# A change to a kernel

A Trainium2 kernel in raw Bass. Each change is traced through the code before it is run; then its result is given, and at the end why.

## The inputs

The reference program's inputs, by name, type and shape:

~~~text
dense_ctx: float32 [2048, 16]
ids: int32 [2048, 16]
tbl_0: float32 [1000, 256]
tbl_1: float32 [1250, 256]
tbl_2: float32 [1000, 256]
tbl_3: float32 [12500, 256]
tbl_4: float32 [1000, 256]
tbl_5: float32 [1250, 256]
tbl_6: float32 [1250, 256]
tbl_7: float32 [12500, 256]
tbl_8: float32 [1000, 256]
tbl_9: float32 [12500, 256]
tbl_10: float32 [12500, 256]
tbl_11: float32 [12500, 256]
tbl_12: float32 [1250, 256]
tbl_13: float32 [1250, 256]
tbl_14: float32 [12500, 256]
tbl_15: float32 [1250, 256]
W_top1: float32 [64, 512]
b_top1: float32 [512]
W_top2: float32 [512, 256]
b_top2: float32 [256]
W_top3: float32 [256, 1]
L0_rec_Ws: float32 [3, 16, 256]
L0_rec_bs: float32 [3, 16]
~~~

## The kernel

This version passes the check below. Parts that the changes do not touch are left out, as marked.

~~~python
from contextlib import ExitStack
import numpy as np
import concourse.bass as bass
from concourse import mybir
F32 = mybir.dt.float32
I32 = mybir.dt.int32
U32 = mybir.dt.uint32
ALU = mybir.AluOpType
ACT = mybir.ActivationFunctionType
P = 128
NF = 16
E = 256
HALVES = 2
NL = 3
NQ = 4
QF = NF // NQ
GROUPS = 4
GR = P // GROUPS
BANK = 512
BLOCK = QF * QF * P
UNITS = ((1, 0), (2, 0), (2, 1), (3, 0), (3, 1), (3, 2))
NU = len(UNITS)
PARTS = ("u0", "u1", "u2", "sq", "u3", "u4", "u5", "i0", "i1")
PAIRS = (("u0", "u1"), ("u2", "sq"), ("u3", "u4"), ("u5",), ("i0", "i1"))
LAST_PARTS = ("u0", "u1", "u2", "sq", "u3", "i0", "u4", "i1", "u5")
LAST_PAIRS = (("u0", "u1"), ("u2", "sq"), ("u3", "u4"), ("i0", "i1"), ("u5",))
NPARTS, NPAIRS = len(PARTS), len(PAIRS)
TILES = NQ * HALVES
TBANK = {(0, 0): 2, (0, 1): 2, (1, 0): 2, (1, 1): 0, (2, 0): 1, (2, 1): 2, (3, 0): 0, (3, 1): 1}
TFORMER = {(0, 0): (2, 1), (0, 1): (0, 0), (1, 0): (0, 1), (1, 1): (3, 0),
           (2, 0): (3, 1), (2, 1): (1, 0), (3, 0): (1, 1), (3, 1): (2, 0)}
FIRST_TBANK = TBANK | {(0, 0): 0, (0, 1): 1}
FIRST_TFORMER = {(1, 1): (0, 0), (2, 0): (0, 1), (2, 1): (1, 0), (3, 0): (1, 1), (3, 1): (2, 0)}
FIRST_READ = (1, 0)
WARM = {"first": 28, "second": 22, "last": 14, "tail": 10, "end": 8}
PROD_RING = 3
INTRA = 6
VECTOR_INNER = (1,)
PIECES = 2
OP = NF // PIECES
SLICES = {1: 5, 2: 6}
TURN = ("feat", "mlp_a", "mlp_b", "yt", "mlp_c")
MLP_SLOTS = ("mlp_a", "mlp_b", "mlp_c")
MLP_GROUP = 4
MLP_STEPS = 7
TAIL_GROUPS = (3, 1)
LAST_OP = 4
TAIL_MOVERS = (("scalar",) * 6 + ("vector",),
               ("scalar", "vector", "scalar", "vector", "scalar", "vector", "scalar"))
VECTOR_SUMS = {(2, 1): 4, (2, 2): 8, (1, 1): 7, (1, 2): 6}
def build(nc, tables, ids, w0t, w12t, bias0, bias12, dense, w1, b1, w2, b2, w3,
          identity, sel0, fold, y_out):
    NB = ids.shape[1] // NF
    H1, H2 = w1.shape[1], w2.shape[2]
    M1, M2 = H1 // P, H2 // P
    KH = w1.shape[0]
    ND = dense.shape[0]
    NT = NB // MLP_GROUP - 1
    LAST = NB - 1
    MC = MLP_GROUP * P
    with ExitStack() as ctx:
        def sb(name, shape, dt=F32):
            return ctx.enter_context(nc.sbuf_tensor(name, shape, dt))
        def ps(name, shape):
            return ctx.enter_context(nc.psum_tensor(name, shape, F32))
        def sem(name):
            return ctx.enter_context(nc.semaphore(name))
        x_rows = sb("x_rows", [P, 2, NF, E])
        xt = sb("xt", [P, 2, HALVES, NF, P])
        sq = sb("sq", [P, HALVES, NF * P])
        prod = sb("prod", [P, PROD_RING, HALVES, BLOCK])
# ... lines 72 to 74 left out
        yt_sb = sb("yt_sb", [P, QF, P])
        z_all = sb("z_all", [P, 2, NL, NF])
        y_last = sb("y_last", [P, QF, GROUPS, 2, LAST_OP])
        outer = sb("outer", [P, PIECES, OP, NF * NF])
        feat = sb("feat", [KH, NB * P])
# ... lines 80 to 96 left out
        t_ps = ps("t_ps", [P, 3, QF, P])
        z_ps = ps("z_ps", [P, 2, BANK])
        y_ps = ps("y_ps", [P, QF, GROUPS, 2, NF])
        turn_ps = ps("turn_ps", [P, BANK])
        zs_ps = ps("zs_ps", [P, BANK])
# ... lines 102 to 108 left out
        copied = sem("copied")
        squared = sem("squared")
        multiplied = sem("multiplied")
# ... lines 112 to 124 left out
        y_copied = sem("y_copied")
# ... lines 126 to 131 left out
        turn_moved = sem("turn_moved")
# ... lines 133 to 135 left out
        SETUP_LOADS = 6
        MLP_LOADS = 6
        GATHER = 16 * QF
        block = ctx.enter_context(nc.Block())
        def tile(b, q, half):
            return TILES * b + HALVES * q + half
        def pairs_of(b):
            return LAST_PAIRS if b == LAST else PAIRS
        def part(b, name):
            return NPARTS * b + (LAST_PARTS if b == LAST else PARTS).index(name)
        def tbank(b, q, half):
            return (FIRST_TBANK if b == 0 else TBANK)[q, half]
        def copies(b, q, half):
            return tile(b, q, 1 - half if (b, q) == (0, FIRST_READ[0]) else half) + 1
        def weights_of(names):
            return 1 if "sq" in names else 3 - len(names) if len(names) == 1 else 0
        def pair_no(b, k):
            return NPAIRS * b + k
        def product(b, u, half):
            return HALVES * (NU * b + u) + half
        def last_unit():
            return x_rows[:, (LAST - 1) % 2, :, :].rearrange("p (h f) e -> p h (f e)", h=HALVES)
        def unit_part(m):
            return part(m // NU, f"u{m % NU}")
        def vector_sums(b, layer):
            return VECTOR_SUMS.get((NB - b, layer), 0)
        def z_count(b, layer):
            n = 2 * NF * b + NF * layer
            return n - vector_count(b, layer)
        def vector_count(b, layer):
            return sum(n for (back, at), n in VECTOR_SUMS.items() if (NB - back, at) <= (b, layer))
        def slices(b, layer):
            return SLICES[layer] if (b, layer) < (LAST - 1, 2) else 0
        def slice_count(b, layer):
            return sum(slices(back, at) for back in range(b + 1) for at in (1, 2) if (back, at) <= (b, layer))
        def op(b):
            return LAST_OP if b == LAST else OP
        def vector_channels(b):
            return NF - LAST_OP if b == LAST else NF
        def piece(b, layer, o):
            return 2 * PIECES * b + vector_channels(b) // op(b) * (layer - 1) + o // op(b)
        def mlp_slot(frame, kind):
            t, at = divmod(frame - MLP_GROUP - 1, MLP_GROUP)
            s = MLP_SLOTS.index(kind)
            if t < 0 or frame > LAST:
                return None
# ... lines 182 to 186 left out
            if frame == LAST:
                return t, M1 + s, range(M1)
            return t, M1 + at - 2, range(M1 // 2 * s, M1 // 2 * (s + 1))
        def ends_step(frame, kind):
            at = mlp_slot(frame, kind)
            return at is not None and at[2].stop in (1, M2 if at[1] == M1 + M2 else M1)
        def has_turn(frame, kind):
            if kind == "feat":
                return 0 <= frame - 2 < NB
            if kind in MLP_SLOTS:
                return ends_step(frame, kind)
            return frame < NB
        def turn(frame, kind):
            before = sum(has_turn(f, k) for f in range(frame) for k in TURN)
            return before + sum(has_turn(frame, k) for k in TURN[:TURN.index(kind)])
        def mlp_turn(t, i):
            for frame in range(NB):
                for kind in MLP_SLOTS:
                    if ends_step(frame, kind) and mlp_slot(frame, kind)[:2] == (t, i):
                        return turn(frame, kind)
        def tail_moves(g, i, engine):
            return sum(TAIL_MOVERS[at // MLP_STEPS][at % MLP_STEPS] == engine for at in range(MLP_STEPS * g + i))
        def wait_tail_moved(waiter, g, i):
            engine = TAIL_MOVERS[g][i]
            moved = {"scalar": tail_moved, "vector": vector_moved}[engine]
            waiter.wait_ge(moved, tail_moves(g, i + 1, engine))
        def tail_bank(g, i):
            lo, hi = tail_columns(g)
            n = hi - lo
            if i == M1 + M2:
                at = 0 if g == 0 else MC - n
                return t_ps[0:1, 2, :, :].rearrange("p f s -> p (f s)")[:, at:at + n]
            if g == 0 and i < 3:
                return t_ps[:, i, :, :].rearrange("p f s -> p (f s)")[:, 0:n]
            if g == 0:
                return (z_ps[:, 0, 0:n], z_ps[:, 1, 0:n], zs_ps[:, 0:n])[i - 3]
            if i < 2:
                return t_ps[:, i, :, :].rearrange("p f s -> p (f s)")[:, 0:n]
            return (z_ps[:, 0, 0:n], z_ps[:, 1, 0:n], zs_ps[:, 0:n], turn_ps[:, 0:n])[i - 2]
        def tail_columns(g):
            first = sum(TAIL_GROUPS[:g]) * P
            return first, first + TAIL_GROUPS[g] * P
        @block.sync
        def _(sp):
# ... lines 231 to 240 left out
            sp.wait_ge(gathered[0][NQ - 1], GATHER)
            sp.dma_start(feat[KH - ND:KH, :], dense).then_inc(mlp_loaded, 16)
            sp.dma_start(w1_sb[:, :], w1).then_inc(mlp_loaded, 16)
            sp.dma_start(b1_sb[:, :], b1).then_inc(mlp_loaded, 16)
# ... lines 245 to 247 left out
            for t in range(NT):
                sp.wait_ge(turn_moved, mlp_turn(t, MLP_STEPS - 1) + 1)
                sp.dma_start(y_out[:, t * MC:(t + 1) * MC], y_row[:, :]).then_inc(stored, 16)
            for g in range(len(TAIL_GROUPS)):
# ... lines 252 to 256 left out
        def _(pool):
            def gather(b, first, last):
                if not b < NB:
                    return
                par = b % 2
                for f in range(first, last):
                    if b >= 2 and (f == first or f % QF == 0):
                        pool.wait_ge(transposed, tile(b - 2, f // QF, 1) + 1)
                    pool.indirect_dma_start(
                        out=x_rows[:, par, f, :], out_offset=None, in_=tables[f],
                        in_offset=bass.IndirectOffsetOnAxis(ap=ids_sb[:, NF * b + f:NF * b + f + 1].bitcast(U32), axis=0),
                    ).then_inc(gathered[par][f // QF], 16)
            def inner_pairs(b, pair, apart):
                pool.wait_ge(copied, tile(b, 2 * pair + 1, 1) + 1)
                pool.wait_ge(contracted, part(b - 1, f"i{pair}") + 1)
                x = xt[:, b % 2, :, 2 * pair * QF:(2 * pair + 2) * QF, :].rearrange("p h (q i) s -> p h q (i s)", i=QF)
                q = 1 if pair == 0 and b in VECTOR_INNER else 0
                for d in apart:
                    at = sum(QF - nearer for nearer in range(1, d)) * P
                    n = (QF - d) * P
                    pool.tensor_tensor(intra[:, pair, :, q:, at:at + n], x[:, :, q:, 0:n],
                                       x[:, :, q:, d * P:d * P + n], ALU.mult).then_inc(intra_done, 1)
            def multiply_last_unit(half):
                q, r = UNITS[NU - 1]
                pool.wait_ge(copied, tile(LAST, q, half) + 1)
                pool.wait_ge(transposed, tile(LAST - 1, NQ - 1, 1) + 1)
                pool.tensor_tensor(
                    last_unit()[:, half, :].rearrange("p (f g s) -> p f g s", f=QF, g=QF),
                    xt[:, LAST % 2, half, q * QF:(q + 1) * QF, :].unsqueeze(2).to_broadcast([P, QF, QF, P]),
                    xt[:, LAST % 2, half, r * QF:(r + 1) * QF, :].unsqueeze(1).to_broadcast([P, QF, QF, P]),
                    ALU.mult).then_inc(pool_multiplied, 1)
            def outer_last(layer):
                if layer == 1:
                    pool.wait_ge(y_copied, 1)
                    pool.wait_ge(z0_moved, NB)
                pool.wait_ge(z_ready, z_count(LAST, layer - 1))
                pool.wait_ge(vector_summed, vector_count(LAST, layer - 1))
                o = NF - LAST_OP
                y = y_last[:, :, :, layer - 1, :].rearrange("p f c o -> p o (f c)")
                pool.tensor_tensor(
                    outer[:, o // OP, o % OP:o % OP + LAST_OP, :].rearrange("p o (g f) -> p o g f", g=NF),
                    y.unsqueeze(2).to_broadcast([P, LAST_OP, NF, NF]),
                    z_all[:, LAST % 2, layer - 1, :].unsqueeze(1).unsqueeze(3).to_broadcast([P, LAST_OP, NF, NF]),
                    ALU.mult).then_inc(pool_outer, 1)
            pool.wait_ge(ids_first, 16)
            gather(0, 0, 2 * QF)
            gather(0, 2 * QF, 3 * QF)
            pool.wait_ge(transposed, tile(0, 1, 1) + 1)
            gather(0, 3 * QF, NF)
            pool.wait_ge(transposed, tile(0, 2, 1) + 1)
            pool.wait_ge(ids_loaded, 16)
            gather(1, 0, QF)
            pool.wait_ge(transposed, tile(0, 3, 0) + 1)
            gather(1, QF, 2 * QF)
            pool.wait_ge(transposed, tile(0, 3, 1) + 1)
            gather(1, 2 * QF, 3 * QF)
            pool.wait_ge(contracted, part(0, "u2") + 1)
            gather(1, 3 * QF, NF)
            pool.wait_ge(transposed, tile(1, 0, 1) + 1)
            gather(2, 0, QF)
            for b in range(1, NB):
                inner_pairs(b, 0, (1,))
                gather(b + 1, 4, 7)
                inner_pairs(b, 0, (2,))
                gather(b + 1, 7, 10)
                inner_pairs(b, 0, (3,))
                gather(b + 1, 10, 12)
                inner_pairs(b, 1, (1,))
                gather(b + 1, 12, 15)
                inner_pairs(b, 1, (2,))
                gather(b + 1, 15, NF)
                gather(b + 2, 0, 2)
                inner_pairs(b, 1, (3,))
                gather(b + 2, 2, 4)
            multiply_last_unit(0)
            multiply_last_unit(1)
            outer_last(1)
            outer_last(2)
        @block.vector
        def _(dve):
            def multiply(b, u):
                q, r = UNITS[u]
                par = b % 2
                m = NU * b + u
                for half in range(HALVES):
                    if (b, q, half) == (0, *FIRST_READ):
                        dve.wait_ge(transposed, tile(b, q, half) + 1)
                    else:
                        dve.wait_ge(copied, copies(b, q, half))
                    if half == 0 and m >= PROD_RING:
                        dve.wait_ge(contracted, unit_part(m - PROD_RING) + 1)
                    dve.tensor_tensor(
                        prod[:, m % PROD_RING, half, :].rearrange("p (f g s) -> p f g s", f=QF, g=QF),
                        t_ps[:, tbank(b, q, half), :, :].unsqueeze(2).to_broadcast([P, QF, QF, P]),
                        xt[:, par, half, r * QF:(r + 1) * QF, :].unsqueeze(1).to_broadcast([P, QF, QF, P]),
                        ALU.mult).then_inc(multiplied, 1)
            def inner_pairs_first(q):
                dve.wait_ge(copied, tile(0, q, 1) + 1)
                x = xt[:, 0, :, q * QF:(q + 1) * QF, :].rearrange("p h i s -> p h (i s)")
                at = 0
                for d in (1, 2, 3):
                    n = (QF - d) * P
                    dve.tensor_tensor(intra[:, q // 2, :, q % 2, at:at + n], x[:, :, 0:n], x[:, :, d * P:d * P + n],
                                      ALU.mult).then_inc(intra_first, 1)
                    at += n
            def inner_pairs_shared(b):
                if b not in VECTOR_INNER:
                    return
                dve.wait_ge(copied, tile(b, 0, 1) + 1)
                dve.wait_ge(contracted, part(b - 1, "i0") + 1)
                x = xt[:, b % 2, :, 0:QF, :].rearrange("p h i s -> p h (i s)")
                at = 0
                for d in (1, 2, 3):
                    n = (QF - d) * P
                    dve.tensor_tensor(intra[:, 0, :, 0, at:at + n], x[:, :, 0:n], x[:, :, d * P:d * P + n],
                                      ALU.mult).then_inc(intra_shared, 1)
                    at += n
            def outer_piece(b, layer, o):
# ... lines 375 to 378 left out
                if m < NF:
                    dve.wait_ge(sliced, slice_count(b, layer))
                else:
                    if layer == 1:
                        dve.wait_ge(z0_moved, b + 1)
                        dve.wait_ge(y_turned, b + 1)
                        if b == LAST:
                            dve.wait_ge(y_copied, 1)
                    dve.wait_ge(z_ready, z_count(b, layer - 1))
                    dve.wait_ge(vector_summed, vector_count(b, layer - 1))
                y = y_ps[:, :, :, layer - 1, o:o + n].rearrange("p f c o -> p o (f c)")
                dve.tensor_tensor(
                    outer[:, o // OP, o % OP:o % OP + n, :].rearrange("p o (g f) -> p o g f", g=NF)[:, :, 0:m, :],
                    y.unsqueeze(2).to_broadcast([P, n, m, NF]),
                    z_all[:, b % 2, layer - 1, 0:m].unsqueeze(1).unsqueeze(3).to_broadcast([P, n, m, NF]),
                    ALU.mult).then_inc(outer_done, 1)
            def outer_pieces(b, layer):
                for o in range(0, vector_channels(b), op(b)):
                    outer_piece(b, layer, o)
            def vector_sum(b, layer, first, last):
                dve.wait_ge(zeroed, 1)
                for o in range(first, last):
                    if o < vector_channels(b):
                        dve.wait_ge(outer_done, piece(b, layer, o) + 1)
                    else:
                        dve.wait_ge(pool_outer, layer)
                    dve.scalar_tensor_tensor(
                        outer[:, o // OP, o % OP, :], outer[:, o // OP, o % OP, :],
                        bias12_sb[:, layer - 1, o:o + 1], zeros[:, :], ALU.add, ALU.max,
                        accum_out=z_all[:, b % 2, layer, o:o + 1]).then_inc(vector_summed, 1)
            def tail_vector_move(g, i):
                lo, hi = tail_columns(g)
                src = tail_bank(g, i)
                dve.wait_ge(tail_ready, MLP_STEPS * g + i + 1)
                if i == M1 + M2:
                    dve.wait_ge(stored, 16 * NT)
                    dve.tensor_copy(y_row[:, lo:hi], src).then_inc(vector_moved, 1)
                    return
                out, bias = (h1[:, i, lo:hi], b1_sb[:, i:i + 1]) if i < M1 else (h2[:, i - M1, lo:hi], b2_sb[:, i - M1:i - M1 + 1])
                dve.tensor_scalar(out, src, bias, 0.0, ALU.add, ALU.max).then_inc(vector_moved, 1)
            dve.memset(zeros[:, :], 0.0).then_inc(zeroed, 1)
            for frame in range(LAST):
# ... lines 421 to 432 left out
                multiply(b, 4)
                multiply(b, 5)
                if b == 0:
                    inner_pairs_first(3)
                inner_pairs_shared(b)
                outer_pieces(b - 1, 2)
            multiply(LAST, 0)
            multiply(LAST, 1)
            multiply(LAST, 2)
            multiply(LAST, 3)
            outer_pieces(LAST - 1, 1)
            multiply(LAST, 4)
            vector_sum(LAST - 1, 1, 12, 16)
            outer_pieces(LAST - 1, 2)
            vector_sum(LAST - 1, 2, 8, 16)
            outer_pieces(LAST, 1)
            vector_sum(LAST, 1, 9, 16)
            outer_pieces(LAST, 2)
            vector_sum(LAST, 2, 10, 16)
            tail_vector_move(0, 6)
            tail_vector_move(1, 1)
            tail_vector_move(1, 3)
            tail_vector_move(1, 5)
        @block.scalar
        def _(act):
            def copy_tile(b, q, half):
                if not b < NB:
                    return
                act.wait_ge(transposed, tile(b, q, half) + 1)
                if (b, q, half) == (0, *FIRST_READ):
                    act.wait_ge(multiplied, product(b, 0, half) + 1)
                if (q, half) == (0, 0) and b >= 2:
                    act.wait_ge(multiplied, product(b - 1, 0, 0))
                    act.wait_ge(turn_ready, turn(b - 2, "yt") + 1)
                    if b == 2:
                        act.wait_ge(intra_first, 3 * NQ)
                    else:
                        act.wait_ge(intra_done, INTRA * (b - 2))
                    if b - 2 in VECTOR_INNER:
                        act.wait_ge(intra_shared, 3 * (VECTOR_INNER.index(b - 2) + 1))
                act.activation(xt[:, b % 2, half, q * QF:(q + 1) * QF, :], t_ps[:, tbank(b, q, half), :, :],
                               ACT.Copy).then_inc(copied, 1)
            def square(b, half):
                if half == 0:
                    act.wait_ge(copied, tile(b, 3, 1) + 1)
                    if b > 0:
                        act.wait_ge(contracted, part(b - 1, "sq") + 1)
                act.activation(sq[:, half, :], xt[:, b % 2, half, :, :].rearrange("p f s -> p (f s)"),
                               ACT.Square).then_inc(squared, 1)
            def rectify(b, k):
                if not 0 <= b < NB:
                    return
                m = pair_no(b, k)
                act.wait_ge(contracted, part(b, pairs_of(b)[k][-1]) + 1)
                if m >= 2:
                    act.wait_ge(summed, m - 1)
                n = INTRA * 2 // GROUPS * P if pairs_of(b)[k][0] == "i0" else BANK
                act.activation(relu0[:, m % 2, 0:n], z_ps[:, m % 2, 0:n], ACT.Relu,
                               bias=bias0_sb[:, :]).then_inc(rectified, 1)
            def move_zs(b):
                if not 0 <= b < NB:
                    return
                act.wait_ge(summed, pair_no(b, NPAIRS - 1) + 1)
                act.activation(zs_sb[:, :], zs_ps[:, 0:P], ACT.Copy).then_inc(zs_moved, 1)
            def move_z0(b):
                if not 0 <= b < NB:
                    return
                act.wait_ge(folded, b + 1)
                act.activation(z_all[:, b % 2, 0, :], zs_ps[:, P:P + NF], ACT.Copy).then_inc(z0_moved, 1)
            def move_yt(b):
                if not b < NB:
                    return
                act.wait_ge(turn_ready, turn(b, "yt") + 1)
                act.activation(yt_sb[:, :, :].rearrange("p f s -> p (f s)"), turn_ps[:, :],
                               ACT.Copy).then_inc(turn_moved, 1)
            def slice_outer(b, layer):
                if b < 0 or slices(b, layer) == 0:
                    return
                if layer == 1:
                    act.wait_ge(z0_moved, b + 1)
                    act.wait_ge(y_turned, b + 1)
                if layer == 2 or b > 0:
                    act.wait_ge(z_ready, z_count(b, layer - 1))
                y = y_ps[:, :, :, layer - 1, :].rearrange("p f c o -> p o (f c)")
                out = outer[:, :, :, :].rearrange("p k i (g f) -> p (k i) g f", g=NF)
                for g in range(NF - slices(b, layer), NF):
                    act.activation(out[:, :, g, :], y, ACT.Copy,
                                   scale=z_all[:, b % 2, layer - 1, g:g + 1]).then_inc(sliced, 1)
            def sum_outer(b, layer, first, last):
                if not 0 <= b < NB:
                    return
                for o in range(first, min(last, NF - vector_sums(b, layer))):
                    if o == first or o % op(b) == 0:
                        act.wait_ge(outer_done, piece(b, layer, o) + 1)
                    act.activation(outer[:, o // OP, o % OP, :], outer[:, o // OP, o % OP, :], ACT.Relu,
                                   bias=bias12_sb[:, layer - 1, o:o + 1],
                                   accum_out=z_all[:, b % 2, layer, o:o + 1]).then_inc(z_ready, 1)
            def move_feat(b):
                if not 0 <= b < NB:
                    return
                act.wait_ge(turn_ready, turn(b + 2, "feat") + 1)
                act.activation(feat[0:NL * NF, b * P:(b + 1) * P], turn_ps[0:NL * NF, 0:P],
                               ACT.Copy).then_inc(turn_moved, 1)
            def copy_y_last():
                act.wait_ge(y_turned, NB)
                act.activation(y_last[:, :, :, :, :], y_ps[:, :, :, :, NF - LAST_OP:NF], ACT.Copy).then_inc(y_copied, 1)
            def mlp_move(t, i):
                act.wait_ge(turn_ready, mlp_turn(t, i) + 1)
                if t == 0 and i == 0:
                    act.wait_ge(mlp_loaded, 16 * MLP_LOADS)
                if i < M1:
                    act.activation(h1[:, i, :], turn_ps[:, :], ACT.Relu,
                                   bias=b1_sb[:, i:i + 1]).then_inc(turn_moved, 1)
                elif i < M1 + M2:
                    act.activation(h2[:, i - M1, :], turn_ps[:, :], ACT.Relu,
                                   bias=b2_sb[:, i - M1:i - M1 + 1]).then_inc(turn_moved, 1)
                else:
                    if t > 0:
                        act.wait_ge(stored, 16 * t)
                    act.activation(y_row[:, :], turn_ps[0:1, :], ACT.Copy).then_inc(turn_moved, 1)
            def tail_move(g, i):
                lo, hi = tail_columns(g)
                src = tail_bank(g, i)
                act.wait_ge(tail_ready, MLP_STEPS * g + i + 1)
                if i < M1:
                    act.activation(h1[:, i, lo:hi], src, ACT.Relu,
                                   bias=b1_sb[:, i:i + 1]).then_inc(tail_moved, 1)
                elif i < M1 + M2:
                    act.activation(h2[:, i - M1, lo:hi], src, ACT.Relu,
                                   bias=b2_sb[:, i - M1:i - M1 + 1]).then_inc(tail_moved, 1)
                else:
                    act.activation(y_row[:, lo:hi], src, ACT.Copy).then_inc(tail_moved, 1)
            def mlp_in(frame, kind):
                if ends_step(frame, kind):
                    mlp_move(*mlp_slot(frame, kind)[:2])
# ... lines 568 to 607 left out
            rectify(LAST - 1, 4)
            sum_outer(LAST - 2, 2, 12, 16)
            copy_tile(LAST, 3, 0)
            move_zs(LAST - 1)
            move_feat(LAST - 2)
            rectify(LAST, 0)
            copy_tile(LAST, 3, 1)
            move_z0(LAST - 1)
            square(LAST, 0)
            square(LAST, 1)
            slice_outer(LAST - 1, 1)
            mlp_in(LAST, "mlp_a")
            rectify(LAST, 1)
            sum_outer(LAST - 1, 1, 0, 4)
            sum_outer(LAST - 1, 1, 4, 8)
            sum_outer(LAST - 1, 1, 8, 12)
            mlp_in(LAST, "mlp_b")
            rectify(LAST, 2)
            rectify(LAST, 3)
            sum_outer(LAST - 1, 1, 12, 16)
            sum_outer(LAST - 1, 2, 0, 4)
            rectify(LAST, 4)
            move_yt(LAST)
            move_zs(LAST)
            sum_outer(LAST - 1, 2, 4, 8)
            copy_y_last()
            move_z0(LAST)
            mlp_in(LAST, "mlp_c")
            move_feat(LAST - 1)
            sum_outer(LAST, 1, 0, 2)
            sum_outer(LAST, 1, 2, 4)
            sum_outer(LAST, 1, 4, 6)
            sum_outer(LAST, 1, 6, 8)
            tail_move(0, 0)
            sum_outer(LAST, 1, 8, 10)
            tail_move(0, 1)
            tail_move(0, 2)
            tail_move(0, 3)
            sum_outer(LAST, 2, 0, 2)
            sum_outer(LAST, 2, 2, 4)
            sum_outer(LAST, 2, 4, 6)
            sum_outer(LAST, 2, 6, 8)
            sum_outer(LAST, 2, 8, 10)
            tail_move(0, 4)
            tail_move(0, 5)
            move_feat(LAST)
            tail_move(1, 0)
            tail_move(1, 2)
# ... lines 656 to 658 left out
        def _(pe):
            def transpose_tile(b, q, half):
                if not b < NB:
                    return
                par = b % 2
                if half == 0:
                    pe.wait_ge(gathered[par][q], GATHER * (b // 2 + 1))
                fq, fhalf = FIRST_TFORMER.get((q, half), (NQ, 0)) if b == 0 else TFORMER[q, half]
                fb = b if (fq, fhalf) < (q, half) else b - 1
                if fb >= 0:
                    pe.wait_ge(copied, copies(fb, fq, fhalf))
                    if fq > 0:
                        pe.wait_ge(multiplied, product(fb, UNITS.index((fq, fq - 1)), fhalf) + 1)
                for i in range(QF):
                    mm = pe.transpose(t_ps[:, tbank(b, q, half), i, :],
                                      x_rows[:, par, q * QF + i, half * P:(half + 1) * P], ident[:, :])
                mm.then_inc(transposed, 1)
            def contract(b, name):
                if not 0 <= b < NB:
                    return
                pairs = pairs_of(b)
                k = next(i for i, names in enumerate(pairs) if name in names)
                slot = pairs[k].index(name)
                m = pair_no(b, k)
                if slot == 0 and m >= 2:
                    pe.wait_ge(rectified, m - 1)
                if name[0] == "i":
                    pair = int(name[1])
                    if b == 0:
                        pe.wait_ge(intra_first, 3 * 2 * (pair + 1))
                    else:
                        pe.wait_ge(intra_done, INTRA * (b - 1) + 3 * (pair + 1))
                    if pair == 0 and b in VECTOR_INNER:
                        pe.wait_ge(intra_shared, 3 * (VECTOR_INNER.index(b) + 1))
                    src = intra[:, pair, :, :, :].rearrange("p h q n -> p h (q n)")
                elif name == "sq":
                    pe.wait_ge(squared, HALVES * (b + 1))
                    src = sq
                elif (b, name) == (LAST, f"u{NU - 1}"):
                    pe.wait_ge(pool_multiplied, 1)
                    src = last_unit()
                else:
                    u = int(name[1])
                    pe.wait_ge(multiplied, product(b, u, 1) + 1)
                    src = prod[:, (NU * b + u) % PROD_RING, :, :]
                n = src.shape[2] // GROUPS
                for half in range(HALVES):
                    if half == 1 and (b, name) == (LAST, f"u{NU - 1}"):
                        pe.wait_ge(pool_multiplied, HALVES)
                    for j in range(GROUPS):
                        mm = pe.matmul(z_ps[j * GR:(j + 1) * GR, m % 2, 0:n], w0_sb[:, half, slot, :],
                                       src[:, half, j * n:(j + 1) * n],
                                       start=(slot == 0 and half == 0),
                                       stop=(slot == len(pairs[k]) - 1 and half == HALVES - 1))
                mm.then_inc(contracted, 1)
            def sum_pairs(b, k):
                if not 0 <= b < NB:
                    return
                m = pair_no(b, k)
                pe.wait_ge(rectified, m + 1)
                if k == 0 and b > 0:
                    pe.wait_ge(z0_moved, b)
                n = INTRA * 2 // GROUPS if pairs_of(b)[k][0] == "i0" else GROUPS
                for c in range(n):
                    mm = pe.matmul(zs_ps[c * GR:(c + 1) * GR, 0:P], sel0_sb[:, weights_of(pairs_of(b)[k]), :],
                                   relu0[:, m % 2, c * P:(c + 1) * P],
                                   start=(k == 0), stop=(k == NPAIRS - 1), skip_group_check=True)
                mm.then_inc(summed, 1)
            def fold_z0(b):
                if not 0 <= b < NB:
                    return
                pe.wait_ge(zs_moved, b + 1)
                pe.matmul(zs_ps[:, P:P + NF], zs_sb[:, :], fold_sb[:, :], start=True, stop=True).then_inc(folded, 1)
            def form_yt(b):
                if not b < NB:
                    return
                pe.wait_ge(turn_moved, turn(b, "yt"))
                pe.wait_ge(copied, tile(b, 3, 1) + 1)
                for half in range(HALVES):
                    for c in range(GROUPS):
                        mm = pe.matmul(turn_ps[c * GR:(c + 1) * GR, :], w12_sb[:, half, :],
                                       xt[:, b % 2, half, c * QF:(c + 1) * QF, :],
                                       start=(half == 0), stop=(half == HALVES - 1))
                mm.then_inc(turn_ready, 1)
            def turn_y(b):
                if not 0 <= b < NB:
                    return
                pe.wait_ge(turn_moved, turn(b, "yt") + 1)
                if b > 0:
                    pe.wait_ge(outer_done, piece(b - 1, 2, NF - 1) + 1)
                for f in range(QF):
                    mm = pe.transpose(y_ps[:, f, :, :, :].rearrange("p c l o -> p (c l o)"), yt_sb[:, f, :],
                                      ident[:, :])
                mm.then_inc(y_turned, 1)
            def form_feat(b):
                if not 0 <= b < NB:
                    return
                pe.wait_ge(turn_moved, turn(b + 2, "feat"))
                pe.wait_ge(z_ready, z_count(b, 2))
                if vector_sums(b, 2) > 0:
                    pe.wait_ge(vector_summed, vector_count(b, 2))
                pe.transpose(turn_ps[0:NL * NF, 0:P], z_all[:, b % 2, :, :].rearrange("p l o -> p (l o)"),
                             ident[:, :]).then_inc(turn_ready, 1)
            def mlp(t, i, ks):
                pe.wait_ge(turn_moved, mlp_turn(t, i))
                if t == 0 and i == 0:
                    pe.wait_ge(mlp_loaded, 16 * MLP_LOADS)
                if i < M1:
                    mm = pe.matmul(turn_ps[:, :], w1_sb[:, i * P:(i + 1) * P], feat[:, t * MC:(t + 1) * MC],
                                   start=True, stop=True)
                elif i < M1 + M2:
                    for k in ks:
                        mm = pe.matmul(turn_ps[:, :], w2_sb[:, k, (i - M1) * P:(i - M1 + 1) * P], h1[:, k, :],
                                       start=(k == 0), stop=(k == M1 - 1))
                else:
                    for k in range(M2):
                        mm = pe.matmul(turn_ps[0:1, :], w3_sb[:, k:k + 1], h2[:, k, :],
                                       start=(k == 0), stop=(k == M2 - 1))
                if i in (M1, M1 + 1) and ks.stop < M1:
                    return
                mm.then_inc(turn_ready, 1)
            def tail_h1(g, i):
                lo, hi = tail_columns(g)
                if i == 0:
                    pe.wait_ge(turn_moved, turn(LAST + 1 + g, "feat") + 1)
                if g == 0 and i == 0:
                    pe.wait_ge(multiplied, product(LAST, NU - 1, 0))
                    pe.wait_ge(rectified, pair_no(LAST, NPAIRS - 1) + 1)
                if g == 1 and i == M1 - 1:
                    wait_tail_moved(pe, 0, M1)
                pe.matmul(tail_bank(g, i), w1_sb[:, i * P:(i + 1) * P], feat[:, NT * MC + lo:NT * MC + hi],
                          start=True, stop=True).then_inc(tail_ready, 1)
            def tail_h2(g, k):
                lo, hi = tail_columns(g)
                wait_tail_moved(pe, g, k)
                if k == 0:
                    if g == 0:
                        pe.wait_ge(z0_moved, LAST + 1)
                    else:
                        wait_tail_moved(pe, 0, M1 + 1)
                for m in range(M2):
                    mm = pe.matmul(tail_bank(g, M1 + m), w2_sb[:, k, m * P:(m + 1) * P], h1[:, k, lo:hi],
                                   start=(k == 0), stop=(k == M1 - 1))
                    if k == M1 - 1:
                        mm.then_inc(tail_ready, 1)
            def tail_y(g):
                lo, hi = tail_columns(g)
                for k in range(M2):
                    wait_tail_moved(pe, g, M1 + k)
                    mm = pe.matmul(tail_bank(g, M1 + M2), w3_sb[:, k:k + 1], h2[:, k, lo:hi],
                                   start=(k == 0), stop=(k == M2 - 1))
                mm.then_inc(tail_ready, 1)
            def mlp_in(frame, kind):
                at = mlp_slot(frame, kind)
                if at is not None:
                    mlp(*at)
            def keep_warm(when):
                out = t_ps[:, 0, 0, :] if when == "last" else turn_ps[:, 0:P] if when == "end" else zs_ps[:, 0:P]
                for _ in range(WARM[when]):
                    pe.transpose(out, ident[:, :], ident[:, :])
            pe.wait_ge(ident_loaded, 16)
            keep_warm("first")
            transpose_tile(0, 0, 0)
            transpose_tile(0, 0, 1)
            keep_warm("second")
            transpose_tile(0, 1, 0)
            transpose_tile(0, 1, 1)
# ... lines 826 to 860 left out
            transpose_tile(LAST, 3, 0)
            contract(LAST - 1, "i1")
            contract(LAST, "u0")
            sum_pairs(LAST - 1, 4)
            contract(LAST, "u1")
            form_feat(LAST - 2)
            fold_z0(LAST - 1)
            transpose_tile(LAST, 3, 1)
            mlp_in(LAST, "mlp_a")
            contract(LAST, "u2")
            contract(LAST, "sq")
            contract(LAST, "u3")
            contract(LAST, "i0")
            mlp_in(LAST, "mlp_b")
            sum_pairs(LAST, 0)
            sum_pairs(LAST, 1)
            contract(LAST, "u4")
            contract(LAST, "i1")
            contract(LAST, "u5")
            sum_pairs(LAST, 2)
            form_yt(LAST)
            sum_pairs(LAST, 3)
            keep_warm("last")
            sum_pairs(LAST, 4)
            fold_z0(LAST)
            turn_y(LAST)
            mlp_in(LAST, "mlp_c")
            form_feat(LAST - 1)
            keep_warm("tail")
            tail_h1(0, 0)
            tail_h1(0, 1)
            tail_h1(0, 2)
            tail_h1(0, 3)
            tail_h2(0, 0)
            tail_h2(0, 1)
            tail_h2(0, 2)
            tail_h2(0, 3)
            keep_warm("end")
            form_feat(LAST)
            tail_y(0)
            tail_h1(1, 0)
            tail_h1(1, 1)
            tail_h1(1, 2)
            tail_h1(1, 3)
            tail_h2(1, 0)
            tail_h2(1, 1)
            tail_h2(1, 2)
            tail_h2(1, 3)
            tail_y(1)
def kernel(**inputs):
# ... lines 911 to 951 left out
    args = [nc.dram_tensor(f"in_{k}", v.shape, mybir.dt.from_np(v.dtype), kind="ExternalInput").ap()
            for k, v in arrays.items()]
    out = nc.dram_tensor("out_y", (1, n), F32, kind="ExternalOutput").ap()
# ... lines 955 to 958 left out
~~~

## The check

Each version is built for the chip and then run in the instruction-level simulator with its race detector on. The run must end, and the outputs must be finite and agree with the reference within bounds. A version can fail by a data race, a semaphore race, a deadlock, NaN or inf, wrong values, a read of memory that it has not written, or a refusal by the build. The simulator fills memory that was never written with NaN and refuses most reads of bytes that still belong to an earlier tile.

## Change 1, to the kernel above

~~~diff
--- before.py
+++ after.py
@@ -22,8 +22,8 @@
 NU = len(UNITS)
 PARTS = ("u0", "u1", "u2", "sq", "u3", "u4", "u5", "i0", "i1")
 PAIRS = (("u0", "u1"), ("u2", "sq"), ("u3", "u4"), ("u5",), ("i0", "i1"))
-LAST_PARTS = ("u0", "u1", "u2", "sq", "u3", "i0", "u4", "i1", "u5")
-LAST_PAIRS = (("u0", "u1"), ("u2", "sq"), ("u3", "u4"), ("i0", "i1"), ("u5",))
+LAST_PARTS = ("u0", "u1", "u2", "sq", "i0", "u3", "i1", "u4", "u5")
+LAST_PAIRS = (("u0", "u1"), ("u2", "sq"), ("i0", "i1"), ("u3", "u4"), ("u5",))
 NPARTS, NPAIRS = len(PARTS), len(PAIRS)
 TILES = NQ * HALVES
 TBANK = {(0, 0): 2, (0, 1): 2, (1, 0): 2, (1, 1): 0, (2, 0): 1, (2, 1): 2, (3, 0): 0, (3, 1): 1}
@@ -32,7 +32,7 @@
 FIRST_TBANK = TBANK | {(0, 0): 0, (0, 1): 1}
 FIRST_TFORMER = {(1, 1): (0, 0), (2, 0): (0, 1), (2, 1): (1, 0), (3, 0): (1, 1), (3, 1): (2, 0)}
 FIRST_READ = (1, 0)
-WARM = {"first": 28, "second": 22, "last": 14, "tail": 10, "end": 8}
+WARM = {"first": 28, "second": 22, "end": 8}
 PROD_RING = 3
 INTRA = 6
 VECTOR_INNER = (1,)
@@ -40,6 +40,7 @@
 OP = NF // PIECES
 SLICES = {1: 5, 2: 6}
 TURN = ("feat", "mlp_a", "mlp_b", "yt", "mlp_c")
+LAST_TURN = ("feat", "mlp_a", "yt", "mlp_b", "mlp_c")
 MLP_SLOTS = ("mlp_a", "mlp_b", "mlp_c")
 MLP_GROUP = 4
 MLP_STEPS = 7
@@ -47,7 +48,7 @@
 LAST_OP = 4
 TAIL_MOVERS = (("scalar",) * 6 + ("vector",),
                ("scalar", "vector", "scalar", "vector", "scalar", "vector", "scalar"))
-VECTOR_SUMS = {(2, 1): 4, (2, 2): 8, (1, 1): 7, (1, 2): 6}
+VECTOR_SUMS = {(2, 2): 4, (1, 1): 10, (1, 2): 6}
 def build(nc, tables, ids, w0t, w12t, bias0, bias12, dense, w1, b1, w2, b2, w3,
           identity, sel0, fold, y_out):
     NB = ids.shape[1] // NF
@@ -165,7 +166,7 @@
         def vector_count(b, layer):
             return sum(n for (back, at), n in VECTOR_SUMS.items() if (NB - back, at) <= (b, layer))
         def slices(b, layer):
-            return SLICES[layer] if (b, layer) < (LAST - 1, 2) else 0
+            return SLICES[layer] if b < LAST - 1 else 0
         def slice_count(b, layer):
             return sum(slices(back, at) for back in range(b + 1) for at in (1, 2) if (back, at) <= (b, layer))
         def op(b):
@@ -197,8 +198,9 @@
                 return ends_step(frame, kind)
             return frame < NB
         def turn(frame, kind):
+            order = LAST_TURN if frame == LAST else TURN
             before = sum(has_turn(f, k) for f in range(frame) for k in TURN)
-            return before + sum(has_turn(frame, k) for k in TURN[:TURN.index(kind)])
+            return before + sum(has_turn(frame, k) for k in order[:order.index(kind)])
         def mlp_turn(t, i):
             for frame in range(NB):
                 for kind in MLP_SLOTS:
@@ -210,13 +212,23 @@
             engine = TAIL_MOVERS[g][i]
             moved = {"scalar": tail_moved, "vector": vector_moved}[engine]
             waiter.wait_ge(moved, tail_moves(g, i + 1, engine))
+        def outer_of(b):
+            if b < LAST:
+                return outer
+            return prod[:, (NU * LAST + 2) % PROD_RING, :, :].rearrange("p k (i n) -> p k i n", n=NF * NF)
+        def y_of(b):
+            if b < LAST:
+                return y_ps
+            return t_ps[:, TBANK[2, 1], :, :].rearrange("p f (c l o) -> p f c l o", c=GROUPS, l=2)
         def tail_bank(g, i):
             lo, hi = tail_columns(g)
             n = hi - lo
             if i == M1 + M2:
                 at = 0 if g == 0 else MC - n
-                return t_ps[0:1, 2, :, :].rearrange("p f s -> p (f s)")[:, at:at + n]
-            if g == 0 and i < 3:
+                return y_ps[0:1, :, :, :, :].rearrange("p f c l o -> p (f c l o)")[:, at:at + n]
+            if g == 0 and i == 2:
+                return y_ps[:, :, :, :, :].rearrange("p f c l o -> p (f c l o)")[:, 0:n]
+            if g == 0 and i < 2:
                 return t_ps[:, i, :, :].rearrange("p f s -> p (f s)")[:, 0:n]
             if g == 0:
                 return (z_ps[:, 0, 0:n], z_ps[:, 1, 0:n], zs_ps[:, 0:n])[i - 3]
@@ -294,7 +306,7 @@
                 o = NF - LAST_OP
                 y = y_last[:, :, :, layer - 1, :].rearrange("p f c o -> p o (f c)")
                 pool.tensor_tensor(
-                    outer[:, o // OP, o % OP:o % OP + LAST_OP, :].rearrange("p o (g f) -> p o g f", g=NF),
+                    outer_of(LAST)[:, o // OP, o % OP:o % OP + LAST_OP, :].rearrange("p o (g f) -> p o g f", g=NF),
                     y.unsqueeze(2).to_broadcast([P, LAST_OP, NF, NF]),
                     z_all[:, LAST % 2, layer - 1, :].unsqueeze(1).unsqueeze(3).to_broadcast([P, LAST_OP, NF, NF]),
                     ALU.mult).then_inc(pool_outer, 1)
@@ -314,7 +326,7 @@
             gather(1, 3 * QF, NF)
             pool.wait_ge(transposed, tile(1, 0, 1) + 1)
             gather(2, 0, QF)
-            for b in range(1, NB):
+            for b in range(1, LAST):
                 inner_pairs(b, 0, (1,))
                 gather(b + 1, 4, 7)
                 inner_pairs(b, 0, (2,))
@@ -328,7 +340,9 @@
                 gather(b + 2, 0, 2)
                 inner_pairs(b, 1, (3,))
                 gather(b + 2, 2, 4)
+            inner_pairs(LAST, 0, (1, 2, 3))
             multiply_last_unit(0)
+            inner_pairs(LAST, 1, (1, 2, 3))
             multiply_last_unit(1)
             outer_last(1)
             outer_last(2)
@@ -386,9 +400,9 @@
                             dve.wait_ge(y_copied, 1)
                     dve.wait_ge(z_ready, z_count(b, layer - 1))
                     dve.wait_ge(vector_summed, vector_count(b, layer - 1))
-                y = y_ps[:, :, :, layer - 1, o:o + n].rearrange("p f c o -> p o (f c)")
+                y = y_of(b)[:, :, :, layer - 1, o:o + n].rearrange("p f c o -> p o (f c)")
                 dve.tensor_tensor(
-                    outer[:, o // OP, o % OP:o % OP + n, :].rearrange("p o (g f) -> p o g f", g=NF)[:, :, 0:m, :],
+                    outer_of(b)[:, o // OP, o % OP:o % OP + n, :].rearrange("p o (g f) -> p o g f", g=NF)[:, :, 0:m, :],
                     y.unsqueeze(2).to_broadcast([P, n, m, NF]),
                     z_all[:, b % 2, layer - 1, 0:m].unsqueeze(1).unsqueeze(3).to_broadcast([P, n, m, NF]),
                     ALU.mult).then_inc(outer_done, 1)
@@ -403,7 +417,7 @@
                     else:
                         dve.wait_ge(pool_outer, layer)
                     dve.scalar_tensor_tensor(
-                        outer[:, o // OP, o % OP, :], outer[:, o // OP, o % OP, :],
+                        outer_of(b)[:, o // OP, o % OP, :], outer_of(b)[:, o // OP, o % OP, :],
                         bias12_sb[:, layer - 1, o:o + 1], zeros[:, :], ALU.add, ALU.max,
                         accum_out=z_all[:, b % 2, layer, o:o + 1]).then_inc(vector_summed, 1)
             def tail_vector_move(g, i):
@@ -439,14 +453,13 @@
             multiply(LAST, 0)
             multiply(LAST, 1)
             multiply(LAST, 2)
+            outer_pieces(LAST - 1, 1)
             multiply(LAST, 3)
-            outer_pieces(LAST - 1, 1)
             multiply(LAST, 4)
-            vector_sum(LAST - 1, 1, 12, 16)
             outer_pieces(LAST - 1, 2)
-            vector_sum(LAST - 1, 2, 8, 16)
+            vector_sum(LAST - 1, 2, 12, 16)
             outer_pieces(LAST, 1)
-            vector_sum(LAST, 1, 9, 16)
+            vector_sum(LAST, 1, 6, 16)
             outer_pieces(LAST, 2)
             vector_sum(LAST, 2, 10, 16)
             tail_vector_move(0, 6)
@@ -524,7 +537,7 @@
                 for o in range(first, min(last, NF - vector_sums(b, layer))):
                     if o == first or o % op(b) == 0:
                         act.wait_ge(outer_done, piece(b, layer, o) + 1)
-                    act.activation(outer[:, o // OP, o % OP, :], outer[:, o // OP, o % OP, :], ACT.Relu,
+                    act.activation(outer_of(b)[:, o // OP, o % OP, :], outer_of(b)[:, o // OP, o % OP, :], ACT.Relu,
                                    bias=bias12_sb[:, layer - 1, o:o + 1],
                                    accum_out=z_all[:, b % 2, layer, o:o + 1]).then_inc(z_ready, 1)
             def move_feat(b):
@@ -535,7 +548,7 @@
                                ACT.Copy).then_inc(turn_moved, 1)
             def copy_y_last():
                 act.wait_ge(y_turned, NB)
-                act.activation(y_last[:, :, :, :, :], y_ps[:, :, :, :, NF - LAST_OP:NF], ACT.Copy).then_inc(y_copied, 1)
+                act.activation(y_last[:, :, :, :, :], y_of(LAST)[:, :, :, :, NF - LAST_OP:NF], ACT.Copy).then_inc(y_copied, 1)
             def mlp_move(t, i):
                 act.wait_ge(turn_ready, mlp_turn(t, i) + 1)
                 if t == 0 and i == 0:
@@ -615,34 +628,34 @@
             move_z0(LAST - 1)
             square(LAST, 0)
             square(LAST, 1)
-            slice_outer(LAST - 1, 1)
             mlp_in(LAST, "mlp_a")
+            sum_outer(LAST - 1, 1, 0, 4)
+            move_yt(LAST)
             rectify(LAST, 1)
-            sum_outer(LAST - 1, 1, 0, 4)
             sum_outer(LAST - 1, 1, 4, 8)
             sum_outer(LAST - 1, 1, 8, 12)
-            mlp_in(LAST, "mlp_b")
+            copy_y_last()
+            sum_outer(LAST - 1, 1, 12, 16)
             rectify(LAST, 2)
             rectify(LAST, 3)
-            sum_outer(LAST - 1, 1, 12, 16)
-            sum_outer(LAST - 1, 2, 0, 4)
+            sum_outer(LAST - 1, 2, 0, 2)
             rectify(LAST, 4)
-            move_yt(LAST)
+            sum_outer(LAST - 1, 2, 2, 3)
             move_zs(LAST)
+            sum_outer(LAST - 1, 2, 3, 4)
+            move_z0(LAST)
             sum_outer(LAST - 1, 2, 4, 8)
-            copy_y_last()
-            move_z0(LAST)
-            mlp_in(LAST, "mlp_c")
+            sum_outer(LAST - 1, 2, 8, 12)
+            mlp_in(LAST, "mlp_b")
             move_feat(LAST - 1)
             sum_outer(LAST, 1, 0, 2)
             sum_outer(LAST, 1, 2, 4)
             sum_outer(LAST, 1, 4, 6)
-            sum_outer(LAST, 1, 6, 8)
             tail_move(0, 0)
-            sum_outer(LAST, 1, 8, 10)
             tail_move(0, 1)
             tail_move(0, 2)
             tail_move(0, 3)
+            mlp_in(LAST, "mlp_c")
             sum_outer(LAST, 2, 0, 2)
             sum_outer(LAST, 2, 2, 4)
             sum_outer(LAST, 2, 4, 6)
@@ -744,10 +757,13 @@
                 if not 0 <= b < NB:
                     return
                 pe.wait_ge(turn_moved, turn(b, "yt") + 1)
-                if b > 0:
+                if b == LAST:
+                    pe.wait_ge(copied, tile(LAST, 2, 1) + 1)
+                    pe.wait_ge(multiplied, product(LAST, 2, 1) + 1)
+                elif b > 0:
                     pe.wait_ge(outer_done, piece(b - 1, 2, NF - 1) + 1)
                 for f in range(QF):
-                    mm = pe.transpose(y_ps[:, f, :, :, :].rearrange("p c l o -> p (c l o)"), yt_sb[:, f, :],
+                    mm = pe.transpose(y_of(b)[:, f, :, :, :].rearrange("p c l o -> p (c l o)"), yt_sb[:, f, :],
                                       ident[:, :])
                 mm.then_inc(y_turned, 1)
             def form_feat(b):
@@ -813,7 +829,7 @@
                 if at is not None:
                     mlp(*at)
             def keep_warm(when):
-                out = t_ps[:, 0, 0, :] if when == "last" else turn_ps[:, 0:P] if when == "end" else zs_ps[:, 0:P]
+                out = turn_ps[:, 0:P] if when == "end" else zs_ps[:, 0:P]
                 for _ in range(WARM[when]):
                     pe.transpose(out, ident[:, :], ident[:, :])
             pe.wait_ge(ident_loaded, 16)
@@ -868,29 +884,27 @@
             transpose_tile(LAST, 3, 1)
             mlp_in(LAST, "mlp_a")
             contract(LAST, "u2")
+            form_yt(LAST)
             contract(LAST, "sq")
-            contract(LAST, "u3")
             contract(LAST, "i0")
-            mlp_in(LAST, "mlp_b")
+            turn_y(LAST)
             sum_pairs(LAST, 0)
             sum_pairs(LAST, 1)
+            contract(LAST, "u3")
+            contract(LAST, "i1")
             contract(LAST, "u4")
-            contract(LAST, "i1")
+            sum_pairs(LAST, 2)
             contract(LAST, "u5")
-            sum_pairs(LAST, 2)
-            form_yt(LAST)
             sum_pairs(LAST, 3)
-            keep_warm("last")
             sum_pairs(LAST, 4)
             fold_z0(LAST)
-            turn_y(LAST)
-            mlp_in(LAST, "mlp_c")
+            mlp_in(LAST, "mlp_b")
             form_feat(LAST - 1)
-            keep_warm("tail")
             tail_h1(0, 0)
             tail_h1(0, 1)
             tail_h1(0, 2)
             tail_h1(0, 3)
+            mlp_in(LAST, "mlp_c")
             tail_h2(0, 0)
             tail_h2(0, 1)
             tail_h2(0, 2)
~~~

### Trace

1. Hunks in order.
- `LAST_PARTS`, `LAST_PAIRS`: order of `contracted` counts and of `z_ps` pairs in the last frame.
- `WARM`: keys "last" and "tail" go.
- `LAST_TURN`, `turn`: order of `turn_ps` uses in frame `LAST`.
- `VECTOR_SUMS`, `slices`: division of sums; no slices for `LAST - 1`.
- `outer_of`, `y_of`: the last frame's outer goes to a `prod` slot, its y to `t_ps` bank 2.
- `tail_bank`: `y_ps` replaces `t_ps` bank 2 for tail step 2 and the result row.
- Pool: `outer_last` output, loop end, regrouped inner pairs around `multiply_last_unit`.
- Vector: `outer_piece` and `vector_sum` operands; order of multiplies, outer pieces and sums.
- Scalar: `sum_outer`, `copy_y_last`, and the order of the final calls.
- PE: waits of `turn_y`, `keep_warm`, and the order of the final calls.

2. Do the part counts match PE order? PE issues u0, u1, u2, sq, i0, u3, i1, u4, u5, which equals `LAST_PARTS`. Pair 2 (i0, i1) and pair 3 (u3, u4) are open together, but `m % 2` puts them in different banks, so one `start` does not clear the other's bits. Contract i0 waits for pair 0 rectified, u3 for pair 1, u5 for pair 2. `rectify(LAST, 2)` waits for i1's count and for `summed` through pair 0, which PE issues before u3. `rectify(LAST, 3)` waits for u4 and pair 1's sum. The width test `[0] == "i0"` finds the new position. The removed `keep_warm` calls leave no missing `WARM` key among the printed calls. Closed.

3. Does the `prod` slot fit and is it free? `(6*LAST + 2) % 3` is 2. Shape [P, 2, 2048] becomes [P, 2, 8, 256], the shape of `outer`. Slot 2 holds u2; u3 and u4 take slots 0 and 1, and u5 goes to `last_unit()` in `x_rows`. The Vector writer waits `z0_moved` at `LAST + 1`, after `fold_z0(LAST)`, which PE issues behind contract u2; the Trainium skill's TensorE page says matmuls complete in program order. Pool's `outer_last(1)` has the wait `pool.wait_ge(z0_moved, NB)`. The slot is free for both.

4. Is `t_ps` bank 2 free for y? Bank 2 holds tile (2,1) of the last frame; (3,0) and (3,1) go to banks 0 and 1. Its readers are the ACT copy and `multiply(LAST, 2)` half 1. `turn_y` waits `copied, tile(LAST, 2, 1) + 1` and `multiplied, product(LAST, 2, 1) + 1`. Four transposes of 128 columns fill 2 KiB. `copy_y_last` reads after `y_turned >= NB`, and the Vector readers wait `y_copied`, so ACT and Vector do not read the bank together.

5. Is `y_ps` free for tail step 2? Its last reader is `outer_pieces(LAST - 1, 2)`. PE's `form_feat(LAST - 1)` comes earlier and waits `z_ready, z_count(b, 2)` and `vector_summed`; those sums follow every outer piece of that layer. The ordering is there, provided that call gets through.

6. Removal of the slices: `slices` is 0 for `LAST - 1` and the `slice_outer(LAST - 1, 1)` call is removed with it. `outer_piece` sets `m` and some waits in omitted lines, so nothing is claimed of them. Sum splits: layer 1 of `LAST - 1` has ACT 0–16 and Vector none; layer 2 has ACT 0–12, Vector 12–16; `LAST` layer 1 has 0–6 and 6–16; layer 2 has 0–10 and 10–16. Each agrees with `VECTOR_SUMS`.

7. Early last-frame progress: ACT moves mlp_a, then `sum_outer(LAST - 1, 1, 0, 4)` waits for a Vector piece that comes after `multiply(LAST, 2)`; no input of that piece needs a later ACT call. `move_yt` follows `form_yt`, which waits only for the feat and mlp_a moves and the last copy. Pool does pair 0, half 0 of the last unit, pair 1, half 1; `intra_done` still rises by 3 per pair in order, and i0, i1 and u5 find their counts. No cycle here.

8. Now the turns. With B turns before frame `LAST`, `LAST_TURN` gives feat B, mlp_a B+1, yt B+2, mlp_b B+3, mlp_c B+4. `turn(LAST + 1, "feat")` sums all kinds over `range(LAST + 1)`, so it is B+5 if mlp_c has a turn. PE issues feat, mlp_a, `form_yt`, mlp_b, then `form_feat(LAST - 1)`, four `tail_h1`, and only then `mlp_in(LAST, "mlp_c")`. Can `form_feat(LAST - 1)` pass?

9. Its wait is `pe.wait_ge(turn_moved, turn(b + 2, "feat"))`, i.e. B+5. ACT's moves up to mlp_b bring `turn_moved` to B+4. The next ACT call is `move_feat(LAST - 1)`, which waits `turn_ready >= B+6`; PE has given B+4. ACT's `mlp_in(LAST, "mlp_c")` stands further behind. The fifth increment can come only from the mlp_c move, which needs PE's mlp_c matmul, queued behind the blocked wait.

10. Does mlp_c have a turn in the last frame? `mlp_slot` is partly left out. The printed `return t, M1 + s, range(M1)` taken alone gives step 6 a stop of 4, which `ends_step` would refuse as M2 is 2. However, sync computes `mlp_turn(t, MLP_STEPS - 1) + 1` for every t below `NT`, so step 6 of t = NT-1 must end in some frame. That group's frames are NB-3, NB-2 and LAST, by `divmod(frame - MLP_GROUP - 1, MLP_GROUP)`. In LAST, mlp_a and mlp_b are steps 4 and 5, and step 6 needs their results in `h2`, so it is mlp_c of LAST. The other reading, a None there, would break the building of the passing kernel at `+ 1`.

11. Could `NT` be 0, leaving no MLP turns? Then the only printed PE and ACT waits on `mlp_loaded`, inside `t == 0 and i == 0`, would never be issued, and the tail would read weights unordered with their loads. The passing kernel therefore has NT at least 1, as `LAST_TURN`'s placing of mlp_b also presumes.

12. Does anything release the cycle? `turn_moved` is incremented only by `move_yt`, `move_feat` and `mlp_move`, all on ACT in queue order. Vector's tail moves use `vector_moved`. Sync waits for `turn_moved` itself. The count stays at B+4.

13. Weighing: the new buffers and pair order close at their waits. The moved `mlp_in(LAST, "mlp_c")` leaves `turn` counting it before the feat turn, while both PE and ACT put it behind. PE and ACT should stop at `form_feat(LAST - 1)` and `move_feat(LAST - 1)` on every schedule. No race was found before that point. The forecast is a deadlock, with a small reserve for the omitted lines of `mlp_slot`.

Verdict before the run: it deadlocks (chance of passing: 4 in 100).

### Result

The version deadlocked.

~~~text
DeadlockException: Deadlock detected!
simulate(): machine quiescent with 17 timeline(s) still parked — deadlock:
  Core 0: ACT waits for PE, PE waits for ACT.
  Core 0: ACT is stuck at I-3527 (Activation, kernel.py:547): turn_ready (Sem136) is 50 and must be >= 52. PE I-6598 (Matmult, kernel.py:776) would add 1, but comes 1 instruction after I-6597, where PE is stuck; 2 more instructions would add to it.
  Core 0: PE is stuck at I-6597 (EventSemaphore, just before kernel.py:776): turn_moved (Sem137) is 50 and must be >= 51. ACT I-3527 (Activation, kernel.py:547) would add 1, but ACT is stuck at it; 2 more instructions would add to it.
  Core 0: SP is stuck at I-74 (DMACopy, kernel.py:262): turn_moved (Sem137) is 50 and must be >= 51. ACT I-3527 (Activation, kernel.py:547) would add 1, but ACT is stuck at it; 2 more instructions 
~~~

## Trying a fix

Steps 8 and 9 found it: PE's 51 and ACT's 52 are B+5 and B+6, with B = 46. A repair must number `mlp_c` after `form_feat(LAST - 1)`, keeping the moved calls; `keep_warm("end")` must then wait for the `mlp_c` move before overwriting `turn_ps`.

~~~diff
--- before.py
+++ after.py
@@ -199,6 +199,10 @@
             return frame < NB
         def turn(frame, kind):
+            if (frame, kind) == (LAST, "mlp_c"):
+                return turn(LAST + 1, "feat") + 1
             order = LAST_TURN if frame == LAST else TURN
             before = sum(has_turn(f, k) for f in range(frame) for k in TURN)
+            if (frame, kind) == (LAST + 1, "feat"):
+                before -= 1
             return before + sum(has_turn(frame, k) for k in order[:order.index(kind)])
         def mlp_turn(t, i):
@@ -830,4 +834,6 @@
                     mlp(*at)
             def keep_warm(when):
+                if when == "end":
+                    pe.wait_ge(turn_moved, turn(LAST + 2, "feat"))
                 out = turn_ps[:, 0:P] if when == "end" else zs_ps[:, 0:P]
                 for _ in range(WARM[when]):
~~~

The feat turn of `LAST - 1` becomes 50 and `mlp_c` 51, matching both queues; `form_feat(LAST)` keeps 52. The new wait for 52 moves is met by ACT's `mlp_c` move, which needs nothing later from PE, so it adds no cycle. It also closes a race that the deadlock hid. The tail's reuse of `y_ps`, `t_ps` and `h1` reads as ordered; the left-out lines remain the main risk. Chance of passing: 84 in 100.

The patched version passed the check.

The run confirms that the new numbers end the cycle; the patched version was not run on a chip. The patch cures the fault and keeps the moved calls. The added wait was not tested alone. "a race that the deadlock hid" is inexact: under the old numbers `tail_h1(0, 0)` waits for 52 ahead of the mlp_c matmul, so the race opens only with the new ones. Moving both `mlp_in(LAST, "mlp_c")` calls back would give up the delay.

## Why change 1 failed

The deciding rule comes from the code: a turn's number must equal its place in both queues. Before the change both queues had `mlp_in(LAST, "mlp_c")` ahead of the feat turn of `LAST - 1`, as `turn` counts it. `keep_warm("end")` uses `turn_ps` without a number, and the wait in `tail_h1(0, 0)` for that feat move covered every earlier reader.

With the new numbers that wait reaches only 51, one short of ACT's mlp_c move, so `keep_warm("end")` needs a wait that reaches 52. The repair without the added wait is not run.

A chip would hang too; the Trainium skill's page on debugging hangs names unsatisfiable semaphore waits as a cause.

The trace in hindsight. The forecast was right. Steps 8 and 9 decided it.

Step 4 is false in "Its readers are the ACT copy and `multiply(LAST, 2)` half 1". `UNITS[1]` is (2, 0), so `multiply(LAST, 1)` half 1 reads that bank too; Vector issues it earlier, ahead of the product waited for.

Step 9 is false in "The fifth increment can come only from the mlp_c move". The next increment in ACT's queue is that of `move_feat(LAST - 1)`, as the message says. It waits for `turn_ready` at 52, which needs both the transpose of `form_feat(LAST - 1)` and the mlp_c matmul, and both stand behind PE's blocked wait. The cycle of step 9 stands.

Steps 10 and 11 inferred the mlp_c turn and NT at least 1 around left-out lines of `mlp_slot`. SP's wait for 51 confirms both. Step 6 left the unseen `m` of `outer_piece` open.

The trace did not examine `keep_warm("end")` against the moved mlp_c copy. The patched version has a wait there.

To carry over. When calls that share a buffer by turn numbers are reordered, recompute the number of every turn and compare it with the call's place in both queues, turns counted for later frames included. Then check that any unnumbered write to that buffer is still ordered after the numbered readers whose turns come before it.
